# A change to a kernel

A Trainium2 kernel in raw Bass. Each change is traced through the code before it is run; then its result is given, and at the end why.

## The inputs

From the reference program:

~~~python
kernel_name = 'mk_dlrm_tower_d1_rec_r8_059f27'
~~~

The reference program's inputs, by name, type and shape:

~~~text
dense_ctx: float32 [2048, 16]
ids: int32 [2048, 26]
tbl_0: float32 [12500, 32]
tbl_1: float32 [1000, 32]
tbl_2: float32 [1250, 32]
tbl_3: float32 [1250, 32]
tbl_4: float32 [1250, 32]
tbl_5: float32 [1000, 32]
tbl_6: float32 [12500, 32]
tbl_7: float32 [1250, 32]
tbl_8: float32 [12500, 32]
tbl_9: float32 [1250, 32]
tbl_10: float32 [12500, 32]
tbl_11: float32 [12500, 32]
tbl_12: float32 [12500, 32]
tbl_13: float32 [125000, 32]
tbl_14: float32 [12500, 32]
tbl_15: float32 [125000, 32]
tbl_16: float32 [1000, 32]
tbl_17: float32 [12500, 32]
tbl_18: float32 [125000, 32]
tbl_19: float32 [12500, 32]
tbl_20: float32 [125000, 32]
tbl_21: float32 [1250, 32]
tbl_22: float32 [1250, 32]
tbl_23: float32 [125000, 32]
tbl_24: float32 [1250, 32]
tbl_25: float32 [1250, 32]
W_top1: float32 [272, 512]
b_top1: float32 [512]
W_top2: float32 [512, 256]
b_top2: float32 [256]
W_top3: float32 [256, 1]
L0_rec_W1: float32 [128, 26, 26]
L0_rec_b1: float32 [128]
L0_rec_W2: float32 [128, 128, 26]
L0_rec_b2: float32 [128]
~~~

## The kernel

This version passes the check below. Lines that stand in the diff are not repeated here, as marked.

~~~python
from contextlib import ExitStack
import concourse.bass as bass
from concourse import mybir
F32 = mybir.dt.float32
I32 = mybir.dt.int32
U32 = mybir.dt.uint32
ALU = mybir.AluOpType
ACT = mybir.ActivationFunctionType
P = 128
F = 26
K = 32
Q4 = P // K
NB = 2048
BLK = 2 * P
BLOCKS = NB // BLK
# ... lines 16 to 71 stand in the diff
        def sb(name, shape, dt=F32):
            return ctx.enter_context(nc.sbuf_tensor(name + "_sb", shape, dt))
# ... lines 74 to 89 stand in the diff
        GA = sb("gram_ab", [P, 2, BLK])
        w1_sb = sb("w1", [P, F, F])
        w1s = sb("w1_sym", [P, V1W])
        w2_sb = sb("w2", [P, F, H])
        scale_sb = sb("scale", [P, NS])
# ... lines 95 to 103 stand in the diff
        wt2_sb = sb("w_top2", [P, D1 // P, D2])
        bt2_sb = sb("b_top2", [P, D2 // P])
        wt3_sb = sb("w_top3", [P, D2 // P])
# ... lines 107 to 120 stand in the diff
        s_bk = sem("cin_bias_ready")
# ... lines 122 to 174 stand in the diff
            with pool.Fori(0, BLOCKS) as g:
                for u in range(2):
                    pool.wait_ge(s_et[u], g + FREE)
                    pool.tensor_copy(idx[u][:], idx_all[:, 2 * g + u, :]).then_inc(s_idx[u], 1)
                    pool.wait_ge(s_idx[u], g + 1)
                    pool.nop(nofuse=True)
                    for f in range(F):
                        pool.indirect_dma_start(
                            out=E[u][:, f * K:(f + 1) * K], out_offset=None, in_=tables[f],
                            in_offset=bass.IndirectOffsetOnAxis(ap=idx[u][:, f:f + 1].bitcast(U32), axis=0),
# ... lines 185 to 203 stand in the diff
                    pe.wait_ge(s_v, i - 7)
                for s in range(4 * i, min(4 * i + 4, NS)):
# ... lines 206 to 370 stand in the diff
                dve.tensor_tensor(V[:, 4 * i:4 * i + n, :],
# ... lines 372 to 401 stand in the diff
    from concourse import mybir
    from concourse.bass_utils import run_bass_kernel_spmd as run
    nc = bacc.Bacc("TRN2", target_bir_lowering=False, num_devices=1)
    arrays = {}
    def given(name, a):
        arrays[name] = np.ascontiguousarray(a)
        return nc.dram_tensor(name, arrays[name].shape, mybir.dt.from_np(arrays[name].dtype),
                              kind="ExternalInput").ap()
    args = [
        given("ids", inputs["ids"]),
        [given(f"tbl_{f}", inputs[f"tbl_{f}"]) for f in range(F)],
        given("dense_t", np.asarray(inputs["dense_ctx"]).T),
        given("w1", inputs["L0_rec_W1"]),
        given("w2t", np.asarray(inputs["L0_rec_W2"]).transpose(1, 2, 0)),
        given("b1", np.asarray(inputs["L0_rec_b1"]).reshape(H, 1)),
        given("b2", np.asarray(inputs["L0_rec_b2"]).reshape(H, 1)),
        given("w_top1_in", inputs["W_top1"]),
        given("b_top1_in", np.asarray(inputs["b_top1"]).reshape(D1 // P, P).T),
        given("w_top2_in", inputs["W_top2"]),
        given("b_top2_in", np.asarray(inputs["b_top2"]).reshape(D2 // P, P).T),
        given("w_top3_in", np.asarray(inputs["W_top3"]).reshape(D2 // P, P).T),
        given("weight_scale", weight_scale(np)),
        given("identity", np.eye(P, dtype=np.float32)),
    ]
    out = nc.dram_tensor("y_out", (NB, 1), F32, kind="ExternalOutput").ap()
    dlrm_program(nc, *args, out)
    return run(nc, [arrays], core_ids=[0]).results[0]["y_out"]
~~~

## The check

Each version is built for the chip and then run in the instruction-level simulator with its race detector on. The run must end, and the outputs must be finite and agree with the reference within bounds. A version can fail by a data race, a semaphore race, a deadlock, NaN or inf, wrong values, a read of memory that it has not written, or a refusal by the build. The simulator fills memory that was never written with NaN and refuses most reads of bytes that still belong to an earlier tile. The race detector takes semaphore waits and drains, with what follows from them, as order. Queue order serves between TensorE's matmuls and transposes, except in the row-tile case below; on another engine it does not order a compute instruction's write after an earlier compute instruction's read, whatever the distance. It also counts as data races, when nothing orders them, two engines on one PSUM bank and 32-partition quadrant, reads included; two matmuls from different row tiles of one tiling mode into one bank and quadrant; and two Pool instructions in which different Q7 cores both read or both write the same 16 partitions, the cores being counted from each operand's start partition. A wait on an engine's compute instruction covers its earlier compute instructions. Most reads of SBUF or PSUM bytes last written under another tensor's name are refused, padding included.

## Change 1, to the kernel above

~~~diff
--- before.py
+++ after.py
@@ -16,56 +16,67 @@
 OCT = 4
 H = 128
 D1, D2, DC = 512, 256, 16
-NA, NX = 13, 5
-NY = NA - 2
-J0 = NY
+P1, P2, C2, C1, S1, S2 = 0, 4, 8, 13, 15, 20
+NA = C1
 def triangle(lo, hi):
     return [(l, l + 1, l, hi) for l in range(lo, hi)]
-SEG_A = [(0, NX, NX, NY), (NY, NA, 0, NY), (NY, NY + 1, NY, NA), (NY + 1, NA, NY + 1, NA)]
-SEG_XY = triangle(0, NX) + triangle(NX, NY)
-SEG_B = triangle(NA, F)
 def place(segs, c):
     out = []
     for s in segs:
         out.append((c,) + s)
         c += (s[1] - s[0]) * (s[3] - s[2])
     return out, c
-PA, C_XY = place(SEG_A, F)
-PXY, C_B = place(SEG_XY, C_XY)
-PB, NQ = place(SEG_B, C_B)
-R0 = C_B
-R1 = NQ - C_XY
-N0 = F - J0 + 1
-N1 = F + 1
+SEG_A, C_S = place(triangle(C1, S1) + [(C1, S1, S1, F), (S1, S2, S2, F)], F)
+SEG_S, C_ONE = place(triangle(S1, S2) + triangle(S2, F), C_S)
+SEG_P, C_B = place(triangle(P1, P2) + triangle(P2, C2), C_ONE + 1)
+SEG_B, NQ = place([(P1, P2, P2, C2), (P1, C2, C2, C1)] + triangle(C2, C1), C_B)
+LO0, HI0 = NA, C_B
+LO1, HI1 = C_S, NQ
+R0, R1 = HI0 - LO0, HI1 - LO1
+N0 = 1 + S1
+N1 = F - C2 + 1
+NC = F + 2
 GJ = 9
-S_J0, S_U, S_G0, S_J1 = 0, F - J0, F - J0 + 1, F - J0 + 2
-S_G1, S_AB = S_J1 + F, S_J1 + F + 1
+S_G0 = 0
+S_J0 = 1
+S_J1 = S_J0 + S1
+S_G1 = S_J1 + F - C2
+S_AB = S_G1 + 1
 NS = S_AB + 2
-V1W = F * F + 2
+V1W = NA * F + (F - NA) ** 2 + 1
+assert R0 <= P and R1 <= P and N0 * Q4 * 8 <= 512 and N1 * Q4 * 4 <= 512 and V1W <= 512
 def weight_scale(np):
     pair = {}
-    for c, l0, l1, m0, m1 in PA + PXY + PB:
+    for c, l0, l1, m0, m1 in SEG_A + SEG_S + SEG_P + SEG_B:
         for l in range(l0, l1):
             for m in range(m0, m1):
-                pair[c + (l - l0) * (m1 - m0) + m - m0] = (min(l, m), max(l, m))
+                pair[c + (l - l0) * (m1 - m0) + m - m0] = (l, m)
     w = np.zeros((P, NS), np.float32)
     times = {1: 6, 2: 2, 3: 1}
-    for r in range(F, R0):
-        l, m = pair[r]
-        w[r, S_G0] = 0.5 if l == m else 1.0
-        for j in range(max(J0, m), F):
-            w[r, S_J0 + j - J0] = 1.0 / times[len({l, m, j})]
-    w[:F, S_U] = 1.0
-    for r in range(R1):
-        l, m = pair[C_XY + r]
-        if l >= NA:
-            w[r, S_G1] = 0.5 if l == m else 1.0
-        for j in range(F):
-            own = (j < NA or j >= m) if l >= NA else (j < NY and (j >= m or j < NX <= l))
-            if own:
-                w[r, S_J1 + j] = 1.0 / times[len({l, m, j})]
+    for c, (l, m) in pair.items():
+        once = {j: 1.0 / times[len({l, m, j})] for j in range(F)}
+        if LO0 <= c < HI0:
+            r = c - LO0
+            if l >= NA:
+                w[r, S_G0] = 0.5 if l == m else 1.0
+                js = [j for j in range(S1) if j < NA or j <= l]
+            else:
+                js = [j for j in range(C2) if j >= m or (j < P2 <= l)]
+            for j in js:
+                w[r, S_J0 + j] = once[j]
+        if LO1 <= c < HI1:
+            r = c - LO1
+            if l < NA:
+                w[r, S_G1] = 0.5 if l == m else 1.0
+                js = [j for j in range(C2, F) if j >= m]
+            else:
+                js = [j for j in range(S1, F) if j >= m or (j < S2 <= l)]
+            for j in js:
+                w[r, S_J1 + j - C2] = once[j]
+    w[C_ONE - LO0, S_J0:S_J0 + S1] = 1.0
+    w[C_ONE - LO1, S_J1 + S1 - C2:S_J1 + F - C2] = 1.0
     w[:GJ * NA, S_AB] = 1.0
-    w[:(F - NA - GJ) * NA, S_AB + 1] = 1.0
+    w[:(NA - GJ) * NA, S_AB + 1] = 1.0
     return w
 def dlrm_program(nc, ids, tables, dense_t, w1, w2t, b1, b2, wt1, bt1, wt2, bt2, wt3, scale, ident, out):
     with ExitStack() as ctx:
@@ -74,16 +85,18 @@
         def sem(name):
             return ctx.enter_context(nc.semaphore(name))
         bank = ctx.enter_context(nc.psum_tensor("bank", [P, 8, 512], F32))
-        shared = sb("shared", [P, max(F * V1W, (N0 + N1) * BLK + NS * H)])
+        T_BANK = (0, 1)
+        HALF_BANK = (2, 3)
+        Z_BANK = (7, 6)
+        T_W, V_W = (N0 + N1) * BLK, NS * H
+        shared = sb("shared", [P, max(F * V1W, T_W + V_W)])
         V1 = shared[:, 0:F * V1W].rearrange("p (j x) -> p j x", x=V1W)
-        V1p = V1[:, :, 0:F * F].rearrange("p j (l m) -> p j l m", m=F)
         T0 = shared[:, 0:N0 * BLK].rearrange("p (j b) -> p j b", b=BLK)
-        T1 = shared[:, N0 * BLK:(N0 + N1) * BLK].rearrange("p (j b) -> p j b", b=BLK)
-        V = shared[:, (N0 + N1) * BLK:(N0 + N1) * BLK + NS * H].rearrange("p (s h) -> p s h", h=H)
-        Qb = [sb(f"products{u}", [P, max(NQ * K, NS * P)]) for u in range(2)]
-        Q = [q[:, 0:NQ * K].rearrange("p (c b) -> p c b", b=K) for q in Qb]
-        SP = Qb[1][:, 0:NS * P].rearrange("p (s r) -> p s r", r=P)
-        BD = [sb(f"blockdiag{u}", [P, K, Q4, N1]) for u in range(2)]
+        T1 = shared[:, N0 * BLK:T_W].rearrange("p (j b) -> p j b", b=BLK)
+        V = shared[:, T_W:T_W + V_W].rearrange("p (s h) -> p s h", h=H)
+        Q = [sb(f"products{u}", [P, NQ, K]) for u in range(2)]
+        SP = Q[1][:].rearrange("p c b -> p (c b)")[:, 0:NS * P].rearrange("p (s r) -> p s r", r=P)
+        BD = [sb(f"blockdiag{u}", [P, K, Q4, NC]) for u in range(2)]
         E = [sb(f"embedding{u}", [P, F * K]) for u in range(2)]
         idx_all = sb("idx_all", [P, NB // P, F], I32)
         idx = [sb(f"idx{u}", [P, F], I32) for u in range(2)]
@@ -95,9 +108,7 @@
         ident_sb = sb("ident", [P, P])
         b_sb = sb("cin_bias", [P, 2])
         bk_sb = sb("cin_bias_k", [P, 2])
-        dense_y = sb("dense_and_y", [K + 1, NB])
-        dense_sb = dense_y[0:DC, :]
-        y_sb = dense_y[K:K + 1, :]
+        dense_sb = sb("dense", [DC, NB])
         wt1_sb = sb("w_top1", [P, 2, D1])
         wt1d_sb = sb("w_top1_dense", [DC, D1])
         bt1_sb = sb("b_top1", [P, D1 // P])
@@ -107,14 +118,17 @@
         z_sb = sb("z", [P, 2, BLK])
         h1_sb = sb("h1", [P, D1 // P, BLK])
         h2_sb = sb("h2", [P, D2 // P, BLK])
+        y_sb = sb("y", [1, BLK])
         s_ids = sem("ids_loaded")
-        s_wload = sem("cin_weights_loaded")
+        s_w1load = sem("w1_loaded")
+        s_w2load = [sem(f"w2_loaded{n}") for n in range(2)]
+        s_cload = sem("constants_loaded")
         s_tload = sem("top_weights_loaded")
-        s_zero = sem("zeroed")
+        s_zero = sem("blockdiag_zeroed")
+        s_ones = sem("blockdiag_ones")
         s_w1s = sem("w1_sym_ready")
         s_v1 = sem("v1_products_ready")
-        s_v1a = sem("v1_copied_by_act")
-        s_v1d = sem("v1_copied_by_dve")
+        s_v1c = [sem("v1_copied_by_act"), sem("v1_copied_by_dve")]
         s_add = sem("weight_sums_step")
         s_vt = sem("weights_transposed")
         s_v = sem("weights_scaled")
@@ -122,53 +136,57 @@
         s_idx = [sem(f"tile_indices_copied{u}") for u in range(2)]
         s_emb = [sem(f"embeddings_gathered{u}") for u in range(2)]
         s_et = [sem(f"embeddings_transposed{u}") for u in range(2)]
-        s_q = [sem(f"products_ready{u}") for u in range(2)]
-        s_bd = [sem(f"blockdiag_ready{u}") for u in range(2)]
+        s_q = [sem(f"tile_operands_ready{u}") for u in range(2)]
         s_p0 = sem("octet_rows0_ready")
-        s_p1 = [sem(f"octet_rows1_ready{u}") for u in range(2)]
+        s_p1 = [sem(f"half_rows1_ready{u}") for u in range(2)]
         s_e0 = [sem(f"rows0_copied{r}") for r in range(2)]
-        s_e1 = [sem(f"rows1_copied{r}") for r in range(2)]
+        s_e1 = [sem(f"rows1_copied{k}") for k in range(2)]
         s_gab = sem("gram_ab_moved")
-        s_z = sem("z_ready")
-        s_za = sem("z1_copied_by_act")
-        s_zd = sem("z2_copied_by_dve")
+        s_z2 = sem("z2_ready")
+        s_z1 = sem("z1_ready")
+        s_zc = sem("z_copied")
         s_h1 = sem("h1_ready")
-        s_h1a = sem("h1_copied_by_act")
-        s_h1d = sem("h1_copied_by_dve")
+        s_h1c = sem("h1_copied")
         s_h2 = sem("h2_ready")
-        s_h2a = sem("h2_copied_by_act")
-        s_h2d = sem("h2_copied_by_dve")
+        s_h2c = sem("h2_copied")
         s_y = sem("y_ready")
-        s_yd = sem("y_copied_by_dve")
+        s_yc = sem("y_copied")
         s_out = sem("y_stored")
         FREE = 1
         GATHERED = 16 * F
-        W_LOADS = 16 * 7
-        T_LOADS = 16 * 7
+        HALVES = 2 * OCT
         QUADS = -(-NS // 4)
+        M1, M2 = D1 // P, D2 // P
         block = ctx.enter_context(nc.Block())
         @block.sync
         def _(sp):
-            sp.dma_start(idx_all[:], ids.rearrange("(t p) f -> p t f", p=P)).then_inc(s_ids, 16)
-            for dst, src in ((w1_sb[:], w1), (w2_sb[:], w2t), (scale_sb[:], scale), (ident_sb[:], ident),
-                             (w1s[:, F * F:F * F + 1], b1), (b_sb[:, 0:1], b1), (b_sb[:, 1:2], b2)):
-                sp.dma_start(dst, src).then_inc(s_wload, 16)
-            for dst, src in ((dense_sb, dense_t),
+            sp.dma_start(w1_sb[:], w1).then_inc(s_w1load, 16)
+            sp.dma_start(w1s[:, V1W - 1:V1W], b1).then_inc(s_w1load, 16)
+            sp.dma_start(w2_sb[:, 0:6, :], w2t[:, 0:6, :]).then_inc(s_w2load[0], 16)
+            sp.dma_start(w2_sb[:, 6:F, :], w2t[:, 6:F, :]).then_inc(s_w2load[1], 16)
+            for dst, src in ((scale_sb[:], scale), (ident_sb[:], ident), (b_sb[:, 0:1], b1), (b_sb[:, 1:2], b2)):
+                sp.dma_start(dst, src).then_inc(s_cload, 16)
+            for dst, src in ((dense_sb[:], dense_t),
                              (wt1_sb[:], wt1[0:2 * H].rearrange("(c p) n -> p c n", p=P)),
                              (wt1d_sb[:], wt1[2 * H:2 * H + DC]),
                              (wt2_sb[:], wt2.rearrange("(c p) n -> p c n", p=P)),
                              (bt1_sb[:], bt1), (bt2_sb[:], bt2), (wt3_sb[:], wt3)):
                 sp.dma_start(dst, src).then_inc(s_tload, 16)
-            with sp.Fori(0, BLOCKS) as g:
+            def spread_gram(g):
                 for r in range(2):
                     sp.wait_ge(s_e0[r], OCT * (g + 1) + FREE)
-                sp.wait_ge(s_z, g + FREE)
-                for n in range(F - NA):
-                    r = n % GJ * NA
-                    sp.dma_start(GA[r:r + NA, n // GJ, :], T0[0:NA, NA - J0 + n, :]).then_inc(s_gab, 16)
-            sp.wait_ge(s_yd, BLOCKS)
-            sp.dma_start(out.rearrange("b o -> o b"), y_sb).then_inc(s_out, 16)
-            sp.wait_ge(s_out, 16)
+                for j in range(NA):
+                    r = j % GJ * NA
+                    sp.dma_start(GA[r:r + NA, j // GJ, :], T0[0:NA, 1 + j, :]).then_inc(s_gab, 16)
+            def store(g):
+                sp.wait_ge(s_yc, g + 1)
+                sp.dma_start(out.rearrange("(g b) o -> g o b", b=BLK)[g], y_sb[:]).then_inc(s_out, 16)
+            spread_gram(0)
+            with sp.Fori(1, BLOCKS) as g:
+                spread_gram(g)
+                store(g - 1)
+            store(BLOCKS - 1)
+            sp.wait_ge(s_out, 16 * (BLOCKS + FREE))
         @block.gpsimd
         def _(pool):
             pool.wait_ge(s_ids, 16)
@@ -185,19 +203,16 @@
                         ).then_inc(s_emb[u], 16)
         @block.tensor
         def _(pe):
-            pe.wait_ge(s_wload, W_LOADS)
+            pe.wait_ge(s_w1load, 32)
             pe.wait_ge(s_w1s, 1)
-            half = V1W // 2
             for j in range(F):
-                if j >= 4:
-                    pe.wait_ge((s_v1a, s_v1d)[j % 2], (j - 4) // 2 + 1)
-                b = j % 4 * 2
-                for n in range(2):
-                    mm = pe.matmul(bank[:, b + n, 0:half], w2_sb[:, j, :], w1s[:, n * half:(n + 1) * half],
-                                   start=True, stop=True)
-                mm.then_inc(s_v1, 1)
-            pe.wait_ge(s_v1a, F // 2)
-            pe.wait_ge(s_v1d, F // 2)
+                if j in (0, 6):
+                    pe.wait_ge(s_w2load[j // 6], 16)
+                if j >= 8:
+                    pe.wait_ge(s_v1c[j % 2], (j - 8) // 2 + 1)
+                pe.matmul(bank[:, j % 8, 0:V1W], w2_sb[:, j, :], w1s[:], start=True, stop=True).then_inc(s_v1, 1)
+            for k in range(2):
+                pe.wait_ge(s_v1c[k], F // 2)
             pe.wait_ge(s_add, 4)
             for i in range(QUADS):
                 if i >= 8:
@@ -206,165 +221,218 @@
                     mm = pe.transpose(bank[:, i % 8, s % 4 * H:(s % 4 + 1) * H], SP[:, s, :], ident_sb[:])
                 mm.then_inc(s_vt, 1)
             pe.wait_ge(s_v, QUADS)
-            pe.wait_ge(s_tload, T_LOADS)
-            pe.sem_inc(s_z, FREE)
+            pe.sem_inc(s_z1, FREE)
             for u in range(2):
                 pe.sem_inc(s_p1[u], FREE)
-            with pe.Fori(0, BLOCKS) as g:
-                for u in range(2):
-                    pe.wait_ge(s_q[u], g + 1)
-                    pe.wait_ge(s_bd[u], g + 1)
-                    for o in range(OCT):
-                        r = o % 2
-                        pe.wait_ge(s_e0[r], OCT * g + 2 * u + o // 2 + FREE)
-                        for b in range(8):
-                            mm = pe.matmul(bank[0:R0, r, b * Q4 * N0:(b + 1) * Q4 * N0],
-                                           Q[u][:, 0:R0, 8 * o + b], BD[u][:, 8 * o + b, :, J0:N1],
-                                           start=True, stop=True)
-                        mm.then_inc(s_p0, 1)
-                        pe.wait_ge(s_e1[r], OCT * g + 2 * u + o // 2 + FREE)
-                        for b in range(8):
-                            mm = pe.matmul(bank[0:R1, 2 + 2 * r + b // 4, b % 4 * Q4 * N1:(b % 4 + 1) * Q4 * N1],
-                                           Q[u][:, C_XY:NQ, 8 * o + b], BD[u][:, 8 * o + b, :, :],
-                                           start=True, stop=True)
+            def tile_sums(g, u):
+                pe.wait_ge(s_q[u], g + 1)
+                for o in range(OCT):
+                    r = o % 2
+                    pe.wait_ge(s_e0[r], OCT * g + 2 * u + o // 2 + FREE)
+                    for b in range(8):
+                        mm = pe.matmul(bank[0:R0, T_BANK[r], b * Q4 * N0:(b + 1) * Q4 * N0],
+                                       Q[u][:, LO0:HI0, 8 * o + b], BD[u][:, 8 * o + b, :, 0:N0],
+                                       start=True, stop=True)
+                    mm.then_inc(s_p0, 1)
+                    for k in range(2):
+                        pe.wait_ge(s_e1[k], HALVES * g + OCT * u + o + FREE)
+                        for b in range(4):
+                            mm = pe.matmul(bank[0:R1, HALF_BANK[k], b * Q4 * N1:(b + 1) * Q4 * N1],
+                                           Q[u][:, LO1:HI1, 8 * o + 4 * k + b],
+                                           BD[u][:, 8 * o + 4 * k + b, :, NC - N1:NC], start=True, stop=True)
                         mm.then_inc(s_p1[u], 1)
+            def z_rows0(g):
                 for r in range(2):
                     pe.wait_ge(s_e0[r], OCT * (g + 1) + FREE)
-                    pe.wait_ge(s_e1[r], OCT * (g + 1) + FREE)
-                for s in range(N0):
-                    pe.matmul(bank[:, 6, 0:BLK], V[0:R0, S_J0 + s, :], T0[0:R0, s, :], start=(s == 0), stop=False)
-                for s in range(F):
-                    pe.matmul(bank[:, 6, 0:BLK], V[0:R1, S_J1 + s, :], T1[0:R1, s, :], start=False, stop=(s == F - 1))
-                pe.matmul(bank[:, 7, 0:BLK], V[0:R0, S_G0, :], T0[0:R0, N0 - 1, :], start=True, stop=False)
-                pe.matmul(bank[:, 7, 0:BLK], V[0:R1, S_G1, :], T1[0:R1, N1 - 1, :], start=False, stop=False)
-                pe.wait_ge(s_gab, 16 * (F - NA) * (g + 1))
-                for c, rows in enumerate((GJ * NA, (F - NA - GJ) * NA)):
-                    mm = pe.matmul(bank[:, 7, 0:BLK], V[0:rows, S_AB + c, :], GA[0:rows, c, :],
+                for s in range(1, N0):
+                    pe.matmul(bank[:, Z_BANK[1], 0:BLK], V[0:R0, s, :], T0[0:R0, s, :], start=(s == 1), stop=False)
+            def z_rest(g):
+                for k in range(2):
+                    pe.wait_ge(s_e1[k], HALVES * (g + 1) + FREE)
+                for s in range(N1 - 1):
+                    mm = pe.matmul(bank[:, Z_BANK[1], 0:BLK], V[0:R1, S_J1 + s, :], T1[0:R1, s, :],
+                                   start=False, stop=(s == N1 - 2))
+                mm.then_inc(s_z2, 1)
+                pe.matmul(bank[:, Z_BANK[0], 0:BLK], V[0:R0, S_G0, :], T0[0:R0, 0, :], start=True, stop=False)
+                pe.matmul(bank[:, Z_BANK[0], 0:BLK], V[0:R1, S_G1, :], T1[0:R1, N1 - 1, :], start=False, stop=False)
+                pe.wait_ge(s_gab, 16 * NA * (g + 1))
+                for c, rows in enumerate((GJ * NA, (NA - GJ) * NA)):
+                    mm = pe.matmul(bank[:, Z_BANK[0], 0:BLK], V[0:rows, S_AB + c, :], GA[0:rows, c, :],
                                    start=False, stop=(c == 1))
-                mm.then_inc(s_z, 1)
-                pe.wait_ge(s_za, g + 1)
-                pe.wait_ge(s_zd, g + 1)
-                for c in range(D1 // P):
+                mm.then_inc(s_z1, 1)
+            def top1(g):
+                pe.wait_ge(s_zc, 2 * (g + 1))
+                for c in range(M1):
                     n = slice(c * P, (c + 1) * P)
-                    pe.matmul(bank[:, 2 + c, 0:BLK], wt1d_sb[:, n], dense_sb[:, bass.ds(g * BLK, BLK)],
-                              start=True, stop=False)
-                    pe.matmul(bank[:, 2 + c, 0:BLK], wt1_sb[:, 0, n], z_sb[:, 0, :], start=False, stop=False)
-                    pe.matmul(bank[:, 2 + c, 0:BLK], wt1_sb[:, 1, n], z_sb[:, 1, :],
-                              start=False, stop=True).then_inc(s_h1, 1)
-                pe.wait_ge(s_h1a, 2 * (g + 1))
-                pe.wait_ge(s_h1d, 2 * (g + 1))
-                for c in range(D2 // P):
-                    for k in range(D1 // P):
-                        mm = pe.matmul(bank[:, c, 0:BLK], wt2_sb[:, k, c * P:(c + 1) * P], h1_sb[:, k, :],
-                                       start=(k == 0), stop=(k == D1 // P - 1))
+                    h = bank[:, Z_BANK[c % 2], 0:BLK]
+                    if c >= 2:
+                        pe.wait_ge(s_h1c, M1 * g + c - 1)
+                    pe.matmul(h, wt1d_sb[:, n], dense_sb[:, bass.ds(g * BLK, BLK)], start=True, stop=False)
+                    pe.matmul(h, wt1_sb[:, 0, n], z_sb[:, 0, :], start=False, stop=False)
+                    pe.matmul(h, wt1_sb[:, 1, n], z_sb[:, 1, :], start=False, stop=True).then_inc(s_h1, 1)
+            def top2(g):
+                pe.wait_ge(s_h1c, M1 * (g + 1))
+                for c in range(M2):
+                    for k in range(M1):
+                        mm = pe.matmul(bank[:, Z_BANK[1 - c], 0:BLK], wt2_sb[:, k, c * P:(c + 1) * P], h1_sb[:, k, :],
+                                       start=(k == 0), stop=(k == M1 - 1))
                     mm.then_inc(s_h2, 1)
-                pe.wait_ge(s_h2a, g + 1)
-                pe.wait_ge(s_h2d, g + 1)
-                for k in range(D2 // P):
-                    mm = pe.matmul(bank[0:1, 6, 0:BLK], wt3_sb[:, k:k + 1], h2_sb[:, k, :],
-                                   start=(k == 0), stop=(k == D2 // P - 1))
+            def top3(g):
+                pe.wait_ge(s_h2c, M2 * (g + 1))
+                for k in range(M2):
+                    mm = pe.matmul(bank[0:1, Z_BANK[0], 0:BLK], wt3_sb[:, k:k + 1], h2_sb[:, k, :],
+                                   start=(k == 0), stop=(k == M2 - 1))
                 mm.then_inc(s_y, 1)
+            tile_sums(0, 0)
+            tile_sums(0, 1)
+            z_rows0(0)
+            z_rest(0)
+            pe.wait_ge(s_tload, 16 * 7)
+            with pe.Fori(1, BLOCKS) as g:
+                tile_sums(g, 0)
+                top1(g - 1)
+                tile_sums(g, 1)
+                top2(g - 1)
+                z_rows0(g)
+                top3(g - 1)
+                pe.wait_ge(s_yc, g)
+                z_rest(g)
+            top1(BLOCKS - 1)
+            top2(BLOCKS - 1)
+            top3(BLOCKS - 1)
         @block.scalar
         def _(act):
+            act.dma_start(idx_all[:], ids.rearrange("(t p) f -> p t f", p=P)).then_inc(s_ids, 16)
+            for u in range(2):
+                ins = act.memzero(BD[u][:])
+            ins.then_inc(s_zero, 1)
             for j in range(0, F, 2):
                 act.wait_ge(s_v1, j + 1)
-                b = j % 4 * 2
-                act.activation(V1[:, j, :].rearrange("p (n x) -> p n x", n=2), bank[:, b:b + 2, 0:V1W // 2],
-                               ACT.Copy).then_inc(s_v1a, 1)
-            act.wait_ge(s_zero, 1)
+                act.activation(V1[:, j, :], bank[:, j % 8, 0:V1W], ACT.Copy).then_inc(s_v1c[0], 1)
             act.wait_ge(s_add, 4)
-            T0o = T0.rearrange("p j (u q o b) -> p u o j q b", u=2, q=Q4, o=OCT)
-            T1o = T1.rearrange("p j (u q o k b) -> p u o k j q b", u=2, q=Q4, o=OCT, k=2)
+            act.wait_ge(s_cload, 16 * 4)
+            act.wait_ge(s_tload, 16 * 7)
+            act.mul(bk_sb[:], b_sb[:], float(K)).then_inc(s_bk, 1)
+            act.wait_ge(s_bk, 1)
+            act.sem_inc(s_out, 16 * FREE)
             for r in range(2):
                 act.sem_inc(s_e0[r], FREE)
                 act.sem_inc(s_e1[r], FREE)
-            with act.Fori(0, BLOCKS) as g:
-                act.wait_ge(s_z, g + FREE)
-                for u in range(2):
-                    act.wait_ge(s_et[u], g + 1 + FREE)
-                    act.wait_ge(s_p1[u], OCT * g + FREE)
-                    for q in range(Q4):
-                        rows = slice(q * K, (q + 1) * K)
-                        ins = act.activation(BD[u][rows, :, q, 0:F],
-                                             Q[u][rows, 0:F, :].rearrange("p i b -> p b i"), ACT.Copy)
-                    ins.then_inc(s_bd[u], 1)
-                    for o in range(OCT):
-                        r = o % 2
-                        n = 2 * OCT * g + OCT * u + o
-                        act.wait_ge(s_p0, n + 1)
-                        act.activation(T0o[0:R0, u, o],
-                                       bank[0:R0, r, :].rearrange("p (b q j) -> p j q b", b=8, q=Q4),
-                                       ACT.Copy).then_inc(s_e0[r], 1)
-                        act.wait_ge(s_p1[u], OCT * g + o + 1 + FREE)
-                        for k in range(2):
-                            ins = act.activation(
-                                T1o[0:R1, u, o, k],
-                                bank[0:R1, 2 + 2 * r + k, 0:4 * Q4 * N1].rearrange("p (b q j) -> p j q b", b=4, q=Q4),
-                                ACT.Copy)
-                        ins.then_inc(s_e1[r], 1)
-                act.wait_ge(s_bk, 1)
-                act.wait_ge(s_z, g + 1 + FREE)
-                act.activation(z_sb[:, 0, :], bank[:, 7, 0:BLK], ACT.Identity, bias=bk_sb[:, 0:1]).then_inc(s_za, 1)
-                for c in (0, 2):
-                    act.wait_ge(s_h1, 4 * g + c + 1)
-                    act.activation(h1_sb[:, c, :], bank[:, 2 + c, 0:BLK], ACT.Relu,
-                                   bias=bt1_sb[:, c:c + 1]).then_inc(s_h1a, 1)
-                act.wait_ge(s_h2, 2 * g + 1)
-                act.activation(h2_sb[:, 0, :], bank[:, 0, 0:BLK], ACT.Relu,
-                               bias=bt2_sb[:, 0:1]).then_inc(s_h2a, 1)
+            T0o = T0.rearrange("p j (u q o b) -> p u o j q b", u=2, q=Q4, o=OCT)
+            T1o = T1.rearrange("p j (u q o k b) -> p u o k j q b", u=2, q=Q4, o=OCT, k=2)
+            def copy_sums(g, u):
+                if u == 0:
+                    act.wait_ge(s_z1, g + FREE)
+                for o in range(OCT):
+                    r = o % 2
+                    act.wait_ge(s_p0, HALVES * g + OCT * u + o + 1)
+                    act.activation(T0o[0:R0, u, o],
+                                   bank[0:R0, T_BANK[r], :].rearrange("p (b q j) -> p j q b", b=8, q=Q4),
+                                   ACT.Copy).then_inc(s_e0[r], 1)
+                    for k in range(2):
+                        act.wait_ge(s_p1[u], HALVES * g + 2 * o + k + 1 + FREE)
+                        act.activation(T1o[0:R1, u, o, k],
+                                       bank[0:R1, HALF_BANK[k], 0:4 * Q4 * N1].rearrange(
+                                           "p (b q j) -> p j q b", b=4, q=Q4),
+                                       ACT.Copy).then_inc(s_e1[k], 1)
+            def copy_z(g):
+                act.wait_ge(s_z2, g + 1)
+                act.activation(z_sb[:, 1, :], bank[:, Z_BANK[1], 0:BLK], ACT.Identity,
+                               bias=bk_sb[:, 1:2]).then_inc(s_zc, 1)
+                act.wait_ge(s_z1, g + 1 + FREE)
+                act.activation(z_sb[:, 0, :], bank[:, Z_BANK[0], 0:BLK], ACT.Identity,
+                               bias=bk_sb[:, 0:1]).then_inc(s_zc, 1)
+            def copy_h1(g):
+                for c in range(M1):
+                    act.wait_ge(s_h1, M1 * g + c + 1)
+                    act.activation(h1_sb[:, c, :], bank[:, Z_BANK[c % 2], 0:BLK], ACT.Relu,
+                                   bias=bt1_sb[:, c:c + 1]).then_inc(s_h1c, 1)
+            def copy_h2(g):
+                for c in range(M2):
+                    act.wait_ge(s_h2, M2 * g + c + 1)
+                    act.activation(h2_sb[:, c, :], bank[:, Z_BANK[1 - c], 0:BLK], ACT.Relu,
+                                   bias=bt2_sb[:, c:c + 1]).then_inc(s_h2c, 1)
+            def copy_y(g):
+                act.wait_ge(s_out, 16 * (g + FREE))
+                act.wait_ge(s_y, g + 1)
+                act.activation(y_sb[:], bank[0:1, Z_BANK[0], 0:BLK], ACT.Copy).then_inc(s_yc, 1)
+            copy_sums(0, 0)
+            copy_sums(0, 1)
+            copy_z(0)
+            with act.Fori(1, BLOCKS) as g:
+                copy_sums(g, 0)
+                copy_h1(g - 1)
+                copy_sums(g, 1)
+                copy_h2(g - 1)
+                copy_y(g - 1)
+                copy_z(g)
+            copy_h1(BLOCKS - 1)
+            copy_h2(BLOCKS - 1)
+            copy_y(BLOCKS - 1)
         @block.vector
         def _(dve):
             for u in range(2):
                 dve.sem_inc(s_et[u], FREE)
-            dve.memset(w1s[:, F * F + 1:V1W], 0.0)
-            dve.wait_ge(s_wload, W_LOADS)
-            dve.tensor_tensor(w1s[:, 0:F * F].rearrange("p (l m) -> p l m", m=F), w1_sb[:],
-                              w1_sb[:].rearrange("p l m -> p m l"), ALU.add).then_inc(s_w1s, 1)
-            dve.tensor_scalar(bk_sb[:], b_sb[:], float(K), None, ALU.mult).then_inc(s_bk, 1)
-            for u in range(2):
-                dve.memset(BD[u][:], 0.0)
+            def pairs(t, j0, j1, l0, l1, m0, m1):
+                low = t[:, :, 0:NA * F].rearrange("p j (l m) -> p j l m", m=F)
+                high = t[:, :, NA * F:V1W - 1].rearrange("p j (l m) -> p j l m", m=F - NA)
+                if l1 <= NA:
+                    return low[:, j0:j1, l0:l1, m0:m1]
+                if m1 <= NA:
+                    return low[:, j0:j1, m0:m1, l0:l1].rearrange("p j m l -> p j l m")
+                return high[:, j0:j1, l0 - NA:l1 - NA, m0 - NA:m1 - NA]
+            w1v = w1s[:].unsqueeze(1)
+            turned = w1_sb[:].rearrange("p m l -> p l m")
+            dve.wait_ge(s_w1load, 32)
+            dve.tensor_tensor(pairs(w1v, 0, 1, 0, NA, 0, F).squeeze(1), w1_sb[:, 0:NA, :], turned[:, 0:NA, :], ALU.add)
+            dve.tensor_tensor(pairs(w1v, 0, 1, NA, F, NA, F).squeeze(1), w1_sb[:, NA:F, NA:F],
+                              turned[:, NA:F, NA:F], ALU.add).then_inc(s_w1s, 1)
             dve.memset(SP, 0.0).then_inc(s_add, 1)
-            dve.wait_ge(s_add, 1)
+            dve.memset(Q[0][:, C_ONE, :], 1.0)
+            dve.wait_ge(s_zero, 1)
             for u in range(2):
                 for q in range(Q4):
-                    ins = dve.memset(BD[u][q * K:(q + 1) * K, :, q, F:N1], 1.0)
-            ins.then_inc(s_zero, 1)
+                    for c in (0, NC - 1):
+                        ins = dve.memset(BD[u][q * K:(q + 1) * K, :, q, c:c + 1], 1.0)
+            ins.then_inc(s_ones, 1)
             for j in range(1, F, 2):
                 dve.wait_ge(s_v1, j + 1)
-                b = j % 4 * 2
-                dve.tensor_copy(V1[:, j, :].rearrange("p (n x) -> p n x", n=2),
-                                bank[:, b:b + 2, 0:V1W // 2]).then_inc(s_v1d, 1)
-            dve.wait_ge(s_v1a, F // 2)
-            dve.wait_ge(s_v1d, F // 2)
-            sums = [(S_J0, J0, F, 0, PA + PXY), (S_J1, 0, NY, C_XY, PXY), (S_J1, 0, F, C_XY, PB)]
-            def target(s0, j0, j1, c0, seg):
+                dve.tensor_copy(V1[:, j, :], bank[:, j % 8, 0:V1W]).then_inc(s_v1c[1], 1)
+            for k in range(2):
+                dve.wait_ge(s_v1c[k], F // 2)
+            dve.wait_ge(s_add, 1)
+            dve.wait_ge(s_w1s, 1)
+            sums = [(S_J0, LO0, 0, NA, SEG_A + SEG_S), (S_J0, LO0, NA, S1, SEG_A + SEG_S), (S_J0, LO0, 0, C2, SEG_P),
+                    (S_J1 - C2, LO1, S1, F, SEG_S), (S_J1 - C2, LO1, C2, F, SEG_P + SEG_B)]
+            parts = [(s0, c0, j0, j1, seg) for s0, c0, j0, j1, segs in sums for seg in segs]
+            def target(s0, c0, j0, j1, seg):
                 c, l0, l1, m0, m1 = seg
                 n = (l1 - l0) * (m1 - m0)
-                return SP[:, s0:s0 + j1 - j0, c - c0:c - c0 + n].rearrange("p j (l m) -> p j l m", l=l1 - l0)
-            for s0, j0, j1, c0, segs in sums:
-                for seg in segs:
-                    c, l0, l1, m0, m1 = seg
-                    ins = dve.tensor_tensor(target(s0, j0, j1, c0, seg), V1p[:, j0:j1, l0:l1, m0:m1],
-                                            V1p[:, m0:m1, l0:l1, j0:j1].rearrange("p m l j -> p j l m"), ALU.add)
+                return SP[:, s0 + j0:s0 + j1, c - c0:c - c0 + n].rearrange("p j (l m) -> p j l m", l=l1 - l0)
+            for s0, c0, j0, j1, seg in parts:
+                _, l0, l1, m0, m1 = seg
+                ins = dve.tensor_tensor(target(s0, c0, j0, j1, seg), pairs(V1, j0, j1, l0, l1, m0, m1),
+                                        pairs(V1, m0, m1, l0, l1, j0, j1).rearrange("p m l j -> p j l m"), ALU.add)
             ins.then_inc(s_add, 1)
             dve.wait_ge(s_add, 2)
-            for s0, j0, j1, c0, segs in sums:
-                for seg in segs:
-                    c, l0, l1, m0, m1 = seg
-                    ins = dve.tensor_tensor(target(s0, j0, j1, c0, seg), target(s0, j0, j1, c0, seg),
-                                            V1p[:, l0:l1, m0:m1, j0:j1].rearrange("p l m j -> p j l m"), ALU.add)
+            for s0, c0, j0, j1, seg in parts:
+                _, l0, l1, m0, m1 = seg
+                ins = dve.tensor_tensor(target(s0, c0, j0, j1, seg), target(s0, c0, j0, j1, seg),
+                                        pairs(V1, l0, l1, m0, m1, j0, j1).rearrange("p l m j -> p j l m"), ALU.add)
             ins.then_inc(s_add, 1)
-            w1p = w1s[:, 0:F * F].rearrange("p (l m) -> p l m", m=F)
-            dve.tensor_copy(SP[:, S_U, 0:F], V1[:, :, F * F])
-            for s, c0, segs in ((S_G0, 0, PA + PXY), (S_G1, C_XY, PB)):
+            dve.tensor_copy(SP[:, S_J0:S_J0 + S1, C_ONE - LO0], V1[:, 0:S1, V1W - 1])
+            dve.tensor_copy(SP[:, S_J1 + S1 - C2:S_J1 + F - C2, C_ONE - LO1], V1[:, S1:F, V1W - 1])
+            for s, c0, segs in ((S_G0, LO0, SEG_A + SEG_S), (S_G1, LO1, SEG_P + SEG_B)):
                 for c, l0, l1, m0, m1 in segs:
                     n = (l1 - l0) * (m1 - m0)
-                    dve.tensor_copy(SP[:, s, c - c0:c - c0 + n].rearrange("p (l m) -> p l m", l=l1 - l0),
-                                    w1p[:, l0:l1, m0:m1])
-            for c, (ja, jb) in enumerate(((NA, NA + GJ), (NA + GJ, F))):
-                ins = dve.tensor_copy(SP[:, S_AB + c, 0:(jb - ja) * NA].rearrange("p (j i) -> p j i", i=NA),
-                                      w1p[:, ja:jb, 0:NA])
+                    dve.tensor_copy(SP[:, s:s + 1, c - c0:c - c0 + n].rearrange("p s (l m) -> p s l m", l=l1 - l0),
+                                    pairs(w1v, 0, 1, l0, l1, m0, m1))
+            for c, (ja, jb) in enumerate(((0, GJ), (GJ, NA))):
+                ins = dve.tensor_copy(
+                    SP[:, S_AB + c:S_AB + c + 1, 0:(jb - ja) * (F - NA)].rearrange("p s (j i) -> p s j i", i=F - NA),
+                    pairs(w1v, 0, 1, ja, jb, NA, F))
             ins.then_inc(s_add, 1)
+            dve.wait_ge(s_cload, 16 * 4)
             for i in range(QUADS):
                 n = min(4, NS - 4 * i)
                 dve.wait_ge(s_vt, i + 1)
@@ -372,30 +440,23 @@
                                   bank[:, i % 8, 0:n * H].rearrange("p (s h) -> p s h", h=H),
                                   scale_sb[:, 4 * i:4 * i + n].unsqueeze(2).broadcast_to([P, n, H]),
                                   ALU.mult).then_inc(s_v, 1)
+            dve.memset(Q[1][:, C_ONE, :], 1.0)
             with dve.Fori(0, BLOCKS) as g:
                 for u in range(2):
                     dve.wait_ge(s_emb[u], GATHERED * (g + 1))
-                    dve.wait_ge(s_p1[u], OCT * g + FREE)
+                    dve.wait_ge(s_p1[u], HALVES * g + FREE)
                     dve.transpose(Q[u][:, 0:F, :].rearrange("p i b -> p (i b)"), E[u][:]).then_inc(s_et[u], 1)
                     dve.wait_ge(s_et[u], g + 1 + FREE)
-                    for c, l0, l1, m0, m1 in PA + PXY + PB:
+                    for q in range(Q4):
+                        rows = slice(q * K, (q + 1) * K)
+                        dve.tensor_copy(BD[u][rows, :, q, 1:1 + F], Q[u][rows, 0:F, :].rearrange("p i b -> p b i"))
+                    for c, l0, l1, m0, m1 in SEG_A + SEG_S + SEG_P + SEG_B:
                         L, M = l1 - l0, m1 - m0
                         ins = dve.tensor_tensor(
                             Q[u][:, c:c + L * M, :].rearrange("p (l m) b -> p l m b", l=L),
                             Q[u][:, l0:l1, :].unsqueeze(2).broadcast_to([P, L, M, K]),
                             Q[u][:, m0:m1, :].unsqueeze(1).broadcast_to([P, L, M, K]), ALU.mult)
                     ins.then_inc(s_q[u], 1)
-                dve.wait_ge(s_z, g + 1 + FREE)
-                dve.tensor_scalar(z_sb[:, 1, :], bank[:, 6, 0:BLK], bk_sb[:, 1:2], None, ALU.add).then_inc(s_zd, 1)
-                for c in (1, 3):
-                    dve.wait_ge(s_h1, 4 * g + c + 1)
-                    dve.tensor_scalar(h1_sb[:, c, :], bank[:, 2 + c, 0:BLK], bt1_sb[:, c:c + 1], 0.0,
-                                      ALU.add, ALU.max).then_inc(s_h1d, 1)
-                dve.wait_ge(s_h2, 2 * g + 2)
-                dve.tensor_scalar(h2_sb[:, 1, :], bank[:, 1, 0:BLK], bt2_sb[:, 1:2], 0.0,
-                                  ALU.add, ALU.max).then_inc(s_h2d, 1)
-                dve.wait_ge(s_y, g + 1)
-                dve.tensor_copy(y_sb[:, bass.ds(g * BLK, BLK)], bank[0:1, 6, 0:BLK]).then_inc(s_yd, 1)
 def kernel(**inputs):
     import numpy as np
     import concourse.bacc as bacc
~~~

### Trace

1. Hunks in order.
   - Constants: new segments, NA = 13, `C_ONE`, N0, N1, NC, NS, V1W, `weight_scale`.
   - Buffers: `shared`, Q and BD resized, SP made a view of Q[1], `dense_sb` and `y_sb` split, bank tables T (0,1), HALF (2,3), Z (7,6).
   - Semaphores: `s_wload` split into `s_w1load`, `s_w2load`, `s_cload`; copies counted by `s_v1c`, `s_zc`, `s_h1c`, `s_h2c`, `s_yc`; `s_out` seeded.
   - Sync: load order, 13 gram DMAs, one store per block.
   - PE: one bank per j in V1, then a software-pipelined block loop.
   - ACT: ids load, BD zeroing, all PSUM copies in the block loop.
   - DVE: packed w1 sums, new SP sums, BD fill in the loop.

2. Sizes. SEG_A holds 3+22+30 = 55 pairs, so C_S = 81. SEG_S holds 36, so C_ONE = 117. SEG_P is 118..137, so C_B = 138. SEG_B adds 16+40+15 = 71, so NQ = 209. R0 = 125, R1 = 128, N0 = 16, N1 = 19, NC = 28, V1W = 338+169+1 = 508, NS = 37. PSUM use is 16·4·8 = 512 and 19·4·4 = 304 columns. The largest SBUF parts are `shared` at 54784 B, Q at 53504 B and BD at 28672 B. With the rest the total is about 194000 B, under the 208 KiB (212992 B) that the Trainium skill's SBUF page leaves usable.

3. Does each triple come once? Pairs with both indices at 13 or above take j < 13, or j in {13,14} with j <= l. Triples within 0..7 come from the SEG_P halves. Two lowest below 13 with largest at 8 or above come from rows 1 with j >= m. Triples all at 15 or above come from the SEG_S halves. Each appears once. `pairs` picks low, turned low or high; every call in `sums` has l1 <= 13, m1 <= 13, or both ranges starting at 13 or above. BD columns 0:16 are one, x0..x14; columns 9:28 are x8..x25, one. The values close.

4. SP. `s_add` steps 1 (memset), 2, 3, 4; the second pass waits for 2. Columns 104 and 36 of `C_ONE` lie outside every target. `Q[1][:, C_ONE, :]` lies inside SP, but its memset follows the DVE wait on `s_vt` for i = 9, after PE's last SP read. Closed.

5. V1 banks. PE at j = 8 waits `s_v1c[0] >= 1`, ACT's copy of bank 0; j = 9 waits DVE's first; j = 25 waits `s_v1c[1] >= 9`, which is the copy of j = 17. Closed by `(j - 8) // 2 + 1`.

6. Weight transposes. PE reads `ident_sb[:]`, now loaded with `.then_inc(s_cload, 16)`. Which wait reaches PE? Before `pe.transpose` PE waits on `s_w1load`, `s_w1s`, `s_w2load`, `s_v1c` and `s_add >= 4`. The only waits on `s_cload` are ACT's, after its V1 copies and its `s_add` wait, and DVE's `dve.wait_ge(s_cload, 16 * 4)`, after the fourth `s_add` increment. Neither precedes a signal that PE consumes before i = 0. The identity load is issued after the w2 loads on the same queue, so PE's waits on `s_w1load` and `s_w2load` do not cover it. So the DMA write of `ident_sb` and PE's read for i = 0..7 are unordered. The removed `pe.wait_ge(s_wload, W_LOADS)` had covered this load. Every line between the V1 loop and the transpose is printed. This is a data race on every run, whatever the actual timing.

7. Tile sums. Per block `s_e0[r]` rises 4, `s_e1[k]` 8, `s_p0` 8, `s_p1[u]` 8. At g = 0, u = 0, o = 0 the waits are 1, from ACT's seeds. At g = 3, u = 1, o = 3 PE waits `s_e0[1] >= 16`, and that bank's last copy, for o = 1, brings it to 1+12+3 = 16. The last wait on `s_e1` in `tile_sums`, at g = 7, is 56+4+3+1 = 64, and matches. DVE refills Q and BD after `s_p1[u] >= 8g+1`, which also covers the earlier rows-0 matmuls. BD ones follow `s_zero`, and `s_q` covers them. Closed.

8. T0, T1 and GA. ACT rewrites them after `s_z1 >= g + 1`. `s_z1` for block g-1 comes after PE's T reads and after the `s_gab` wait. The sync engine rewrites GA after `s_e0` of block g, hence after that `s_z1`. Closed.

9. Z banks in the pipelined loop. `top2(g-1)` at c = 0 writes `Z_BANK[1 - c]`, bank 6; ACT reads it in `copy_h2(g-1)`. PE next runs `z_rows0(g)`, writing `Z_BANK[1]`, also bank 6, with `start=(s == 1)`. Does its wait cover ACT's read? It waits `s_e0[r] >= 4(g+1)+1`, met by ACT's `copy_sums(g, 1)`, which stands before `copy_h2(g - 1)`. The `s_h2c` wait is only in `top3`, after `z_rows0`. So at g = 1 PE may overwrite h2 row block 0 before or during ACT's read. This is a second data race, a bank conflict that may also damage values.

10. Remaining. `top1` c = 2 waits `s_h1c >= 4g+1` before reusing bank 7: closed. `z_rest(g)` waits `s_yc >= g` before bank 7: closed. Store and `copy_y` alternate through `s_yc` and `s_out`. `s_out` carries 16 from ACT before its first DMA, against the skill's rule that a DMA semaphore be 0 at first use. Its values are still ordered, and how the builder treats it cannot be settled here. No wait cycle appears: ACT's sums, h1, sums, h2, y, z order matches PE's.

11. Weighing. The unordered identity load is certain on every schedule and met first, in the setup phase. The bank 6 reuse follows at the first loop trip. Both are data races. A refusal over the seeded DMA semaphore or `act.memzero` is a smaller possibility. The forecast is that the race detector fails this version.

Verdict before the run: it fails with a data race (chance of passing: 3 in 100).

### Result

The version failed with a data race.

~~~text
RaceCondition: Single-core race (core 0)
READ(ident_sb) without proper synchronization with prior op WRITE(ident_sb) that updates constants_loaded to 32, but this READ only waited on constants_loaded >= 0. The prior op is SDMA packets on HWDGE queue of SP (qSPDynamicHW) engines 0,1,2,3,4,5,6,7,8,9,10,11,12,13,14,15 (#5 on engine 0).
Prior Instruction I-57 :  SP DMACopy out=[dt.float32@ident_sb_set:[[128, 128], [1, 128]]] in=[dt.float32@identity_set:[[128, 128], [1, 128]]] queue=qSPDynamicHW mode=Copy oob_is_err=True cce_op=AluOpType.bypass single_packet=False ant_dge_precooked=True  update:S[constants_loaded]+=16
Current Instruction I-366 :  PE Matmult wait:S[weight_sums_step]>=4 out=[dt.float32@bank_set:[[4096, 128], [1, 128]]] in=[dt.float32@ident_sb_set:[[128, 128], [1, 128]], dt.float32@products1_sb_set:[[6688, 128], [1, 128]]] start_tensor_calc=True stop_tensor_calc=True is_transpose=True tile_size=(128, 128) tile_position=(0, 0) 
~~~

## Trying a fix

Step 6 found this fault. I-57, the SP load of `ident_sb`, brings `constants_loaded` to 32; I-366, PE's transpose, waits only for `weight_sums_step` 4. PE needs all four loads, 64. Step 9's separate bank 6 reuse is mended too.

~~~diff
--- before.py
+++ after.py
@@ -215,4 +215,5 @@
                 pe.wait_ge(s_v1c[k], F // 2)
             pe.wait_ge(s_add, 4)
+            pe.wait_ge(s_cload, 16 * 4)
             for i in range(QUADS):
                 if i >= 8:
@@ -294,4 +295,5 @@
                 tile_sums(g, 1)
                 top2(g - 1)
+                pe.wait_ge(s_h2c, M2 * g - 1)
                 z_rows0(g)
                 top3(g - 1)
~~~

The count of 64 places every PE read of the identity after its load. `M2 * g - 1` is 1 at g = 1 and 13 at g = 7, exactly ACT's bank 6 read of block g - 1. ACT reaches it after sums PE has already produced, so no cycle arises. Tensor sizes stay the same. The seeded `s_out` and values not yet run remain the main risks, but a pass is likely. Chance of passing: 85 in 100.

The patched version passed the check.

The run confirms that the two added waits together pass; the patched version was not run on a chip. The patch cures the fault and keeps the split loads and the pipelined block loop. PE's first transpose now also waits for the scale and bias loads, which share the semaphore and its full count. Neither hunk was tested alone, so the need for the bank 6 wait rests on the code, and no other place to mend shows there.

## Why change 1 failed

A DMA's data has landed for a reader once the reader is ordered after the full completion count; a load's place on its queue alone supplies no such order. The Trainium skill's DMA page states this. Before the change, `pe.wait_ge(s_wload, W_LOADS)` gave PE that order for all seven setup loads, 16·7 = 112, the identity included.

A chip has the same hazard, since nothing orders the DMA write before PE's read. Whether the bytes would arrive late there was not run.

The trace in hindsight. The forecast was right, and step 6 decided it. The recount holds: `NQ` 209, `R0` 125, `R1` 128, `V1W` 508, `NS` 37, and `s_e0[1] >= 16` at g = 3, u = 1, o = 3.

Step 9's second race follows from the code: `z_rows0(g)` rewrites bank 6 with no wait on ACT's first `copy_h2(g - 1)` read. The first run stopped before PE reached its block loop, so it neither showed nor excluded this race. The patched version orders the two with `pe.wait_ge(s_h2c, M2 * g - 1)`. That race alone was not run.

Step 10's doubts about the seeded `s_out`, and step 11's about `act.memzero`, are settled for build and simulator, since the patched version keeps both and passes.

To carry over. When one load semaphore is split into several and a consumer's combined wait is dropped, list every buffer the old wait covered and check, for each engine that reads it, that its first read is ordered after the new semaphore's full count, by its own wait or through another engine that waited. When PSUM banks are reused in a newly pipelined loop, check that the wait before each `start=True` covers the last reader of that bank.
